# A change to a kernel

A Trainium2 kernel in raw Bass. Each change is traced through the code before it is run; then its result is given, and at the end why.

## The inputs

From the reference program:

~~~python
kernel_name = 'mk_adj_resnorm_d1_adj_768_e9c01b'
_drawn_inputs = setup_inputs
def setup_inputs(seed: int = 0):
    np.random.seed(seed)
    _w = jnp.asarray
    def _rec_inputs():
        import jax
        import jax.numpy as jnp
        _gk = jax.random.key(seed)
        x = -0.0001538 + 1 * jax.random.normal(jax.random.fold_in(_gk, 1), (128, 128, 768), jnp.float32)
        _a = jax.random.bernoulli(jax.random.fold_in(_gk, 2), 0.0625, (128, 128, 128))
        _af = _a.astype(jnp.float32)
        _af = _af * jax.random.uniform(jax.random.fold_in(_gk, 3), (128, 128, 128), jnp.float32, 0.05, 0.999992)
        adj = _af
        return x, adj
    x, adj = _rec_inputs()
    def _L0_gnn_setup():
        import jax, jax.numpy as jnp
        import numpy as np
        B, N, D, H = (8, 1024, 768, 12)
        HD = D // H
        def _split_heads(x):
            b, n, _ = x.shape
            return x.reshape(b, n, H, HD).transpose(0, 2, 1, 3)
        key = jax.random.key(seed)
        ks = jax.random.split(key, 10)
        input_graph = jax.random.normal(ks[0], (B, N, D), dtype=jnp.float32)
        u = jax.random.uniform(ks[1], (B, N, N), dtype=jnp.float32)
        keep = jax.random.uniform(ks[2], (B, N, N)) < 0.15
        adj = jnp.where(keep, u, 0.0)
        s = 1.0 / np.sqrt(D)
        Wq = jax.random.normal(ks[3], (D, D), dtype=jnp.float32) * s
        bq = jnp.zeros((D,), dtype=jnp.float32)
        Wk = jax.random.normal(ks[4], (D, D), dtype=jnp.float32) * s
        bk = jnp.zeros((D,), dtype=jnp.float32)
        Wv = jax.random.normal(ks[5], (D, D), dtype=jnp.float32) * s
        bv = jnp.zeros((D,), dtype=jnp.float32)
        beta = jnp.asarray(0.1, dtype=jnp.float32)
        return {'input_graph': input_graph, 'adj': adj, 'Wq': Wq, 'bq': bq, 'Wk': Wk, 'bk': bk, 'Wv': Wv, 'bv': bv, 'beta': beta}
    _L0_gnn_all = _L0_gnn_setup()
    _L0_gnn_in = {k: v for k, v in _L0_gnn_all.items() if k in ('Wq', 'bq', 'Wk', 'bk', 'Wv', 'bv', 'beta', )}
    del _L0_gnn_all
    return {
        "x": x,
        "adj": adj,
        "L0_gnn_Wq": _L0_gnn_in["Wq"],
        "L0_gnn_bq": _L0_gnn_in["bq"],
        "L0_gnn_Wk": _L0_gnn_in["Wk"],
        "L0_gnn_bk": _L0_gnn_in["bk"],
        "L0_gnn_Wv": _L0_gnn_in["Wv"],
        "L0_gnn_bv": _L0_gnn_in["bv"],
        "L0_gnn_beta": _L0_gnn_in["beta"],
    }
def setup_inputs(seed=0):
    import zlib
    import numpy as np
    out = dict(_drawn_inputs(seed))
    spreads = {'L0_gnn_bq': (0.0, 0.1), 'L0_gnn_bk': (0.0, 0.1), 'L0_gnn_bv': (0.0, 0.1)}
    factors = {}
    for name, (base, spread) in spreads.items():
        noise = np.random.default_rng([zlib.crc32(name.encode()), seed]).standard_normal(out[name].shape)
        drawn = base * np.exp(spread * noise) if base else spread * noise
        out[name] = jnp.asarray(drawn.astype(out[name].dtype))
    for name, factor in factors.items():
        out[name] = (out[name] * factor).astype(out[name].dtype)
    return out
~~~

## The kernel

This version passes the check below. Lines that stand in the diff are not repeated here, as marked.

~~~python
from contextlib import ExitStack
import concourse.bass as bass
from concourse import mybir
F32 = mybir.dt.float32
F32R = mybir.dt.float32r
ACT = mybir.ActivationFunctionType
ALU = mybir.AluOpType
AX = mybir.AxisListType
EPS = 1e-5
MASKED = -9000000000000000.0
def resnorm_attention(nc, x, adj, Wq, bq, Wk, bk, Wv, bv, beta, out):
    B, N, D = x.shape
    P = 128
    assert N == P and D % P == 0
    HD = 64
    HEADS = D // HD
    C = D // P
    PAIRS = HEADS // 2
    GB = 4
    GROUPS = B // GB
# ... lines 21 to 31 stand in the diff
    out_g = out.rearrange("(n g) r d -> n r g d", g=GB)
    adj_g = adj.rearrange("(n g) r k -> n r g k", g=GB)
    ctx = ExitStack()
    with ctx:
        def sb(name, shape, dt=F32):
            return ctx.enter_context(nc.sbuf_tensor(name, shape, dt))
        def sem(name):
            return ctx.enter_context(nc.semaphore(name))
        w_hi = sb("w_hi", [P, C, 3 * D], F32R)
        w_lo = sb("w_lo", [P, C, 3 * D], F32R)
        x_in = sb("x_in", [P, GB, D])
        xT_hi = sb("xT_hi", [P, C, ROWS], F32R)
        xT_lo = sb("xT_lo", [P, C, ROWS], F32R)
        y = sb("y", [P, GB, D])
        v = sb("v", [P, GB, HEADS, 2, HD], F32R)
        q_hi = sb("q_hi", [P, ROWS], F32R)
        q_lo = sb("q_lo", [P, ROWS], F32R)
        k_hi = sb("k_hi", [P, GB, 2, N], F32R)
        k_lo = sb("k_lo", [P, GB, 2, N], F32R)
        probs = sb("probs", [P, 2 * GB, N])
        pT_hi = sb("pT_hi", [P, GB, N], F32R)
        pT_lo = sb("pT_lo", [P, GB, N], F32R)
        mask = sb("mask", [P, GB, N])
        closed = sb("closed", [P, 2, N])
        ident = sb("ident", [P, P])
        bv_all = sb("bv_all", [P, D])
        bq_col = sb("bq_col", [P, PAIRS])
        bk_col = sb("bk_col", [P, PAIRS])
        beta_col = sb("beta_col", [P, 1])
        negmax = sb("negmax", [P, 2 * GB])
        rowsum = sb("rowsum", [P, 2 * GB])
        rinv = sb("rinv", [P, 2 * GB])
        stats = sb("stats", [P, GB, 2, 6])
        moments = sb("moments", [P, GB, 2])
        std = sb("std", [P, GB])
        rstd = sb("rstd", [P, GB])
# ... lines 68 to 77 stand in the diff
        small_loaded = sem("small_loaded")
        x_loaded = sem("x_loaded")
        adj_loaded = sem("adj_loaded")
        ident_zeroed = sem("ident_zeroed")
        ident_ready = sem("ident_ready")
        k_zeroed = sem("k_zeroed")
        bq_scaled = sem("bq_scaled")
        mask_step = sem("mask_step")
# ... lines 86 to 91 stand in the diff
        negmax_ready = sem("negmax_ready")
        exp_ready = sem("exp_ready")
        rinv_ready = sem("rinv_ready")
        probs_ready = sem("probs_ready")
        pT_ready = sem("pT_ready")
        pT_rounded = sem("pT_rounded")
        pT_split = sem("pT_split")
        attn_ready = sem("attn_ready")
        y_half = sem("y_half")
        y_added = sem("y_added")
        y_filled = sem("y_filled")
        y_free = sem("y_free")
        stats_done = sem("stats_done")
        var_ready = sem("var_ready")
        std_ready = sem("std_ready")
        rstd_ready = sem("rstd_ready")
        normed = sem("normed")
        waits_passed = sem("waits_passed")
        pieces = [(w, c, at) for w, at in ((Wv, 2 * D), (Wq, 0), (Wk, D)) for c in range(C)]
        def tile_of(i, k):
            return i * TILES + (FIRST_TILES + k)
        def halves(i, hp, half):
            return i * HALVES + (2 * hp + half + 1)
        def wait_alone(engine, semaphore, value):
            engine.wait_ge(semaphore, value)
            engine.sem_inc(waits_passed, 1)
        block = ctx.enter_context(nc.Block())
        @block.sync
        def _(sp):
            def load_x(i):
                sp.dma_start(x_in[:, :, :], x_g[i]).then_inc(x_loaded, 16)
            def load_adj(i):
                sp.dma_start(mask[:, :, :], adj_g[i]).then_inc(adj_loaded, 16)
            def store_y(i):
                wait_alone(sp, normed, i + 1)
                sp.dma_start(out_g[i], y[:, :, :]).then_inc(y_free, 16)
            load_x(0)
            for n, (w, c, _at) in enumerate(pieces):
                if n >= GB:
                    sp.wait_ge(w_split, n - GB + 1)
                sp.dma_start(y[:, n % GB, :], w[c * P:(c + 1) * P, :]).then_inc(w_loaded[n % GB], 16)
# ... lines 133 to 139 stand in the diff
                load_adj(i + 1)
                store_y(i)
            store_y(GROUPS - 1)
            sp.wait_ge(y_free, 16 * (GROUPS + 1))
        @block.gpsimd
        def _(pool):
            def make_mask(i):
                wait_alone(pool, adj_loaded, (i + 1) * 16)
                for r in range(GB // 2):
                    step = i * (3 * GB // 2) + 3 * r
                    part = mask[:, 2 * r:2 * r + 2, :]
                    pool.tensor_scalar(closed[:, :, :], part, 0.0, MASKED, ALU.is_le, ALU.mult).then_inc(mask_step, 1)
                    wait_alone(pool, mask_step, step + 1)
                    pool.tensor_scalar(part, part, beta_col[:, 0:1], None, ALU.mult).then_inc(mask_step, 1)
                    pool.wait_ge(mask_step, step + 2)
                    done = pool.tensor_tensor(part, part, closed[:, :, :], ALU.add)
                    done.then_inc(mask_step, 1)
                    wait_alone(pool, mask_step, step + 3)
                pool.sem_inc(mask_ready, 1)
            def fill_y(i):
                pool.wait_ge(y_free, i * 16 + 16)
                pool.wait_ge(x_loaded, i * 16 + 16)
                for g in range(GB):
                    done = pool.tensor_tensor(y[:, g, :], x_in[:, g, :], bv_all[:, :], ALU.add)
                done.then_inc(y_filled, 1)
            def normalise_probs(i, hp):
                for half in range(2):
                    pool.wait_ge(rinv_ready, halves(i, hp, half))
                    part = probs[:, half * GB:(half + 1) * GB, :]
                    scale = rinv[:, half * GB:(half + 1) * GB].unsqueeze(2).broadcast_to([P, GB, N])
                    pool.tensor_tensor(part, part, scale, ALU.mult).then_inc(probs_ready, 1)
            def group(i, last):
                normalise_probs(i, 0)
                fill_y(i)
                for hp in range(1, PAIRS):
                    normalise_probs(i, hp)
                if not last:
                    make_mask(i + 1)
            pool.dma_start(bv_all[:, :], bv.unsqueeze(0).broadcast_to([P, D])).then_inc(small_loaded, 16)
            pool.dma_start(beta_col[:, :], beta.unsqueeze(0).broadcast_to([P, 1])).then_inc(small_loaded, 16)
            pool.dma_start(bq_col[:, :], bq.rearrange("(n p) -> p n", p=P),
                           allow_slow_non_contiguous=True).then_inc(small_loaded, 16)
            pool.dma_start(bk_col[:, :], bk.rearrange("(n p) -> p n", p=P),
                           allow_slow_non_contiguous=True).then_inc(small_loaded, 16)
            pool.memset(ident[:, :], 0.0).then_inc(ident_zeroed, 1)
            pool.wait_ge(ident_zeroed, 1)
            pool.affine_select(out=ident[:, :], in_=ident[:, :], compare_op=ALU.not_equal, fill=1.0, base=0,
                               pattern=[[-1, P]], channel_multiplier=1).then_inc(ident_ready, 1)
            pool.memset(eps[:, :], EPS)
            pool.memset(k_hi[:, :, :, :].bitcast(F32), 0.0)
            pool.memset(k_lo[:, :, :, :].bitcast(F32), 0.0).then_inc(k_zeroed, 1)
            pool.wait_ge(small_loaded, 64)
            make_mask(0)
            with pool.Fori(0, GROUPS - 1) as i:
                group(i, False)
# ... lines 195 to 205 stand in the diff
                    pe.matmul(bank[:, :], hi, xT_lo[:, c, :], start=False, stop=False)
                    done = pe.matmul(bank[:, :], w_lo[:, c, at:at + P], xT_hi[:, c, :],
                                     start=False, stop=c == C - 1)
                if n == C:
# ... lines 210 to 217 stand in the diff
                    pe.matmul(bank[:, :VH], xT_hi[:, c, rows], w_hi[:, c, cols], start=c == 0, stop=False)
                    pe.matmul(bank[:, :VH], xT_hi[:, c, rows], w_lo[:, c, cols], start=False, stop=False)
# ... lines 220 to 231 stand in the diff
                pe.wait_ge(proj_lo, tile_of(i, Q_AT[hp] + 1) + 1)
                for g in range(GB):
                    to = score_ps[g // 2][:, (g % 2) * 2 * N:(g % 2 + 1) * 2 * N]
                    rows = slice(g * N, (g + 1) * N)
                    pe.matmul(to, q_hi[:, rows], k_hi[:, g, :, :], start=True, stop=False)
                    pe.matmul(to, q_hi[:, rows], k_lo[:, g, :, :], start=False, stop=False)
# ... lines 238 to 257 stand in the diff
            def group(i, last):
                for hp in range(PAIRS):
                    k = Q_AT[hp]
# ... lines 261 to 309 stand in the diff
            group(GROUPS - 1, True)
        @block.scalar
        def _(act):
            def q_rounded(i, hp):
                t = tile_of(i, Q_AT[hp])
# ... lines 315 to 321 stand in the diff
                act.wait_ge(proj_ready, tile_of(i, k) + 1)
# ... lines 323 to 355 stand in the diff
            def group(i, last):
                for hp in range(PAIRS):
                    if hp == PAIRS // 2:
                        for g in range(GB):
# ... lines 360 to 396 stand in the diff
                               scale=SCALE if at == 0 else 1.0).then_inc(w_rounded, 1)
# ... lines 398 to 404 stand in the diff
        @block.vector
        def _(dve):
# ... lines 407 to 453 stand in the diff
                dve.reciprocal(rinv[:, part], rowsum[:, part]).then_inc(rinv_ready, 1)
            def add_to_y(i, hp, half):
                if hp == 0 and half == 0:
# ... lines 457 to 463 stand in the diff
            def y_stats(i, half):
                dve.wait_ge(y_added, halves(i, PAIRS - 1, half))
                for g in (2 * half, 2 * half + 1):
                    for s in range(2):
                        done = dve.bn_stats(stats[:, g, s, :], y[:, g, s * (D // 2):(s + 1) * (D // 2)])
                done.then_inc(stats_done, 1)
            def layernorm(i):
                wait_alone(dve, stats_done, 2 * i + 2)
                for g in range(GB):
                    done = dve.bn_aggr(moments[:, g, :], stats[:, g, :, :].rearrange("p s k -> p (s k)"))
                done.then_inc(var_ready, 1)
                dve.wait_ge(std_ready, i + 1)
                dve.reciprocal(rstd[:, :], std[:, :]).then_inc(rstd_ready, 1)
                dve.wait_ge(rstd_ready, i + 1)
                for g in range(GB):
                    done = dve.tensor_scalar(y[:, g, :], y[:, g, :], moments[:, g, 0:1], rstd[:, g:g + 1],
                                             ALU.subtract, ALU.mult)
                done.then_inc(normed, 1)
            def group(i, last):
                for hp in range(PAIRS):
                    if hp == PAIRS // 2:
                        for g in range(GB):
# ... lines 486 to 497 stand in the diff
                    k_split(i, hp)
                    if hp >= 2:
# ... lines 500 to 544 stand in the diff
            for n, (_w, c, at) in enumerate(pieces):
                dve.wait_ge(w_rounded, n + 1)
                dve.scalar_tensor_tensor(w_lo[:, c, at:at + D], y[:, n % GB, :], SCALE if at == 0 else 1.0,
                                         w_hi[:, c, at:at + D].bitcast(F32), ALU.mult,
                                         ALU.subtract).then_inc(w_split, 1)
# ... lines 550 to 556 stand in the diff
_INS = ["x", "adj", "L0_gnn_Wq", "L0_gnn_bq", "L0_gnn_Wk", "L0_gnn_bk", "L0_gnn_Wv", "L0_gnn_bv", "L0_gnn_beta"]
def kernel(**inputs):
    import numpy as _np
    import concourse.bacc as _bacc
    from concourse import mybir as _mybir
    from concourse.bass_utils import run_bass_kernel_spmd as _run
    nc = _bacc.Bacc("TRN2", target_bir_lowering=False, num_devices=1)
    arrays, args = {}, []
    for name in _INS:
        a = _np.ascontiguousarray(inputs[name])
        if a.ndim == 0:
            a = a.reshape(1)
        arrays[f"in_{name}_dram"] = a
        args.append(nc.dram_tensor(f"in_{name}_dram", a.shape, _mybir.dt.from_np(a.dtype), kind="ExternalInput").ap())
    args.append(nc.dram_tensor("out_0_dram", inputs["x"].shape, _mybir.dt.from_np(_np.dtype("float32")),
                               kind="ExternalOutput").ap())
    resnorm_attention(nc, *args)
    r = _run(nc, [arrays], core_ids=[0])
    return r.results[0]["out_0_dram"]
~~~

## The check

Each version is built for the chip and then run in the instruction-level simulator with its race detector on. The run must end, and the outputs must be finite and agree with the reference within bounds. A version can fail by a data race, a semaphore race, a deadlock, NaN or inf, wrong values, a read of memory that it has not written, or a refusal by the build. The simulator fills memory that was never written with NaN and refuses most reads of bytes that still belong to an earlier tile. The race detector takes semaphore waits and drains, with what follows from them, as order. Queue order serves between TensorE's matmuls and transposes, except in the row-tile case below; on another engine it does not order a compute instruction's write after an earlier compute instruction's read, whatever the distance. It also counts as data races, when nothing orders them, two engines on one PSUM bank and 32-partition quadrant, reads included; two matmuls from different row tiles of one tiling mode into one bank and quadrant; and two Pool instructions in which different Q7 cores both read or both write the same 16 partitions, the cores being counted from each operand's start partition. A wait on an engine's compute instruction covers its earlier compute instructions. Most reads of SBUF or PSUM bytes last written under another tensor's name are refused, padding included.

## Change 1, to the kernel above

~~~diff
--- before.py
+++ after.py
@@ -21,11 +21,14 @@
     ROWS = GB * N
     VH = D // 2
     SCALE = HD ** -0.5
+    BANKS = 4
     Q_AT = [0, 2, 4, 4 + 2 + GB, 4 + 4 + GB, 4 + 6 + GB]
     V1_AT = 6
-    X_AT = 2 * PAIRS + GB
-    V0_AT = X_AT + 2 * GB
-    TILES = V0_AT + GB
+    NEXT_AT = 2 * PAIRS + GB
+    X_AT = [NEXT_AT, NEXT_AT + 2, NEXT_AT + 5, NEXT_AT + 8]
+    V0_AT = [NEXT_AT + 4, NEXT_AT + 7, NEXT_AT + 10, NEXT_AT + 11]
+    TILES = NEXT_AT + 3 * GB
+    assert TILES % BANKS == 0
     FIRST_TILES = 3 * GB
     HALVES = 2 * PAIRS
     x_g = x.rearrange("(n g) r d -> n r g d", g=GB)
@@ -68,10 +71,10 @@
         eps = sb("eps", [P, 1])
         def bank(name):
             return ctx.enter_context(nc.psum_tensor(name, [P, 512], F32))
-        proj_ps = [bank("proj_ps0"), bank("proj_ps1")]
+        proj_ps = [bank(f"proj_ps{n}") for n in range(BANKS)]
         score_ps = [bank("score_ps0"), bank("score_ps1")]
-        pT_ps = [bank("pT_ps0"), bank("pT_ps1")]
-        attn_ps = [bank("attn_ps0"), bank("attn_ps1")]
+        pT_ps = bank("pT_ps")
+        attn_ps = bank("attn_ps")
         w_loaded = [sem(f"w_loaded{s}") for s in range(GB)]
         w_rounded = sem("w_rounded")
         w_split = sem("w_split")
@@ -86,6 +89,7 @@
         mask_ready = sem("mask_ready")
         proj_ready = sem("proj_ready")
         proj_hi = sem("proj_hi")
+        k_first_hi = sem("k_first_hi")
         proj_lo = sem("proj_lo")
         scores_ready = sem("scores_ready")
         scores_masked = sem("scores_masked")
@@ -133,7 +137,7 @@
                 if n == 0:
                     load_adj(0)
             with sp.Fori(0, GROUPS - 1) as i:
-                wait_alone(sp, proj_ready, tile_of(i, V0_AT - TILES))
+                wait_alone(sp, proj_ready, tile_of(i, X_AT[-1] + 2 - TILES))
                 wait_alone(sp, y_filled, i + 1)
                 load_x(i + 1)
                 wait_alone(sp, scores_masked, halves(i, PAIRS - 1, 1))
@@ -195,11 +199,11 @@
             group(GROUPS - 1, True)
         @block.tensor
         def _(pe):
-            def project(i, k, at, first, n, m):
+            def project(i, k, at, n, m):
                 t = tile_of(i, k)
-                bank = proj_ps[k % 2]
+                bank = proj_ps[k % BANKS]
                 if m == 0:
-                    pe.wait_ge(proj_lo, t - 1)
+                    pe.wait_ge(proj_lo, t - BANKS + 1)
                 for c in range(m, n):
                     hi = w_hi[:, c, at:at + P]
                     pe.matmul(bank[:, :], hi, xT_hi[:, c, :], start=c == 0, stop=False)
@@ -210,8 +214,8 @@
                     done.then_inc(proj_ready, 1)
             def project_v(i, k, g, v_half):
                 t = tile_of(i, k)
-                bank = proj_ps[k % 2]
-                pe.wait_ge(proj_lo, t if k == V0_AT or k == V0_AT - TILES else t - 1)
+                bank = proj_ps[k % BANKS]
+                pe.wait_ge(proj_lo, t - BANKS + 1 if v_half else tile_of(i, X_AT[g] + 2))
                 cols = slice(2 * D + v_half * VH, 2 * D + (v_half + 1) * VH)
                 rows = slice(g * N, (g + 1) * N)
                 for c in range(C):
@@ -220,12 +224,13 @@
                     done = pe.matmul(bank[:, :VH], xT_lo[:, c, rows], w_hi[:, c, cols],
                                      start=False, stop=c == C - 1)
                 done.then_inc(proj_ready, 1)
-            def transpose_x(i, k, g, x_half, wait=True):
+            def transpose_x(i, g, x_half, wait=True):
+                k = X_AT[g] + x_half
                 if wait:
-                    pe.wait_ge(proj_lo, tile_of(i, k) - 1)
+                    pe.wait_ge(proj_lo, tile_of(i, k) - BANKS + 1)
                 for j in range(C // 2):
                     c = x_half * (C // 2) + j
-                    done = pe.transpose(proj_ps[k % 2][:, j * N:(j + 1) * N], x_in[:, g, c * P:(c + 1) * P],
+                    done = pe.transpose(proj_ps[k % BANKS][:, j * N:(j + 1) * N], x_in[:, g, c * P:(c + 1) * P],
                                         ident[:, :])
                 done.then_inc(proj_ready, 1)
             def scores(i, hp):
@@ -238,20 +243,18 @@
                     done = pe.matmul(to, q_lo[:, rows], k_hi[:, g, :, :], start=False, stop=True)
                     if g % 2 == 1:
                         done.then_inc(scores_ready, 1)
-            def transpose_probs(i, hp):
-                for half in range(2):
-                    pe.wait_ge(probs_ready, halves(i, hp, half))
-                    for j in range(GB):
-                        done = pe.transpose(pT_ps[half][:, j * N:(j + 1) * N], probs[:, half * GB + j, :],
-                                            ident[:, :])
-                    done.then_inc(pT_ready, 1)
+            def transpose_probs(i, hp, half):
+                pe.wait_ge(probs_ready, halves(i, hp, half))
+                for j in range(GB):
+                    done = pe.transpose(pT_ps[:, j * N:(j + 1) * N], probs[:, half * GB + j, :], ident[:, :])
+                done.then_inc(pT_ready, 1)
             def attend(i, hp, half):
                 pe.wait_ge(pT_split, halves(i, hp, half))
-                if hp > 0:
-                    pe.wait_ge(y_added, halves(i, hp - 1, half))
+                if hp > 0 or half > 0:
+                    pe.wait_ge(y_added, halves(i, hp, half) - 1)
                 for j in range(GB):
                     g, h = 2 * half + j // 2, 2 * hp + j % 2
-                    to = attn_ps[half][:, j * 2 * HD:(j + 1) * 2 * HD]
+                    to = attn_ps[:, j * 2 * HD:(j + 1) * 2 * HD]
                     pe.matmul(to, pT_hi[:, j, :], v[:, g, h, :, :], start=True, stop=False)
                     done = pe.matmul(to, pT_lo[:, j, :], v[:, g, h, :, :], start=False, stop=True)
                 done.then_inc(attn_ready, 1)
@@ -261,49 +264,62 @@
                     if hp == PAIRS // 2:
                         for g in range(GB):
                             project_v(i, V1_AT + g, g, 1)
-                    project(i, k, hp * P, True, C // 2, 0)
-                    if hp >= 2:
-                        transpose_probs(i, hp - 2)
-                    project(i, k, hp * P, True, C, C // 2)
+                    project(i, k, hp * P, C // 2, 0)
+                    if hp >= 2:
+                        transpose_probs(i, hp - 2, 0)
+                    project(i, k, hp * P, C, C // 2)
+                    if hp >= 2:
+                        attend(i, hp - 2, 0)
+                        transpose_probs(i, hp - 2, 1)
                     if hp >= 1:
                         scores(i, hp - 1)
-                    if hp >= 2:
-                        attend(i, hp - 2, 0)
-                    project(i, k + 1, D + hp * P, True, C, 0)
+                    project(i, k + 1, D + hp * P, C, 0)
                     if hp >= 2:
                         attend(i, hp - 2, 1)
                 if last:
-                    transpose_probs(i, PAIRS - 2)
+                    transpose_probs(i, PAIRS - 2, 0)
                     scores(i, PAIRS - 1)
                     attend(i, PAIRS - 2, 0)
+                    transpose_probs(i, PAIRS - 2, 1)
                     attend(i, PAIRS - 2, 1)
-                    transpose_probs(i, PAIRS - 1)
+                    transpose_probs(i, PAIRS - 1, 0)
                     attend(i, PAIRS - 1, 0)
+                    transpose_probs(i, PAIRS - 1, 1)
                     attend(i, PAIRS - 1, 1)
                     return
                 pe.wait_ge(x_loaded, i * 16 + 32)
-                between = [lambda: transpose_probs(i, PAIRS - 2), lambda: scores(i, PAIRS - 1),
-                           lambda: attend(i, PAIRS - 2, 0), lambda: attend(i, PAIRS - 2, 1)]
-                for g in range(GB):
-                    transpose_x(i, X_AT + 2 * g, g, 0)
-                    transpose_x(i, X_AT + 2 * g + 1, g, 1)
-                    between[g]()
-                project_v(i, V0_AT, 0, 0)
-                project_v(i, V0_AT + 1, 1, 0)
-                transpose_probs(i, PAIRS - 1)
-                project_v(i, V0_AT + 2, 2, 0)
+                transpose_x(i, 0, 0)
+                transpose_x(i, 0, 1)
+                transpose_probs(i, PAIRS - 2, 0)
+                scores(i, PAIRS - 1)
+                transpose_x(i, 1, 0)
+                attend(i, PAIRS - 2, 0)
+                transpose_probs(i, PAIRS - 2, 1)
+                transpose_x(i, 1, 1)
+                project_v(i, V0_AT[0], 0, 0)
+                transpose_x(i, 2, 0)
+                transpose_x(i, 2, 1)
+                attend(i, PAIRS - 2, 1)
+                project_v(i, V0_AT[1], 1, 0)
+                transpose_x(i, 3, 0)
+                transpose_x(i, 3, 1)
+                transpose_probs(i, PAIRS - 1, 0)
+                project_v(i, V0_AT[2], 2, 0)
                 attend(i, PAIRS - 1, 0)
-                project_v(i, V0_AT + 3, 3, 0)
+                transpose_probs(i, PAIRS - 1, 1)
+                project_v(i, V0_AT[3], 3, 0)
                 attend(i, PAIRS - 1, 1)
             pe.wait_ge(x_loaded, 16)
             pe.wait_ge(ident_ready, 1)
-            for g in range(GB):
+            for g in range(2):
                 for x_half in range(2):
-                    k = X_AT + 2 * g + x_half - TILES
-                    transpose_x(0, k, g, x_half, wait=g > 0)
+                    transpose_x(-1, g, x_half, wait=False)
             pe.wait_ge(w_split, C)
             for g in range(GB):
-                project_v(0, V0_AT + g - TILES, g, 0)
+                project_v(-1, V0_AT[g], g, 0)
+                if g + 2 < GB:
+                    transpose_x(-1, g + 2, 0)
+                    transpose_x(-1, g + 2, 1)
             pe.wait_ge(w_split, 3 * C)
             with pe.Fori(0, GROUPS - 1) as i:
                 group(i, False)
@@ -315,7 +331,7 @@
                 act.wait_ge(proj_ready, t + 1)
                 if hp > 0:
                     act.wait_ge(scores_ready, halves(i, hp - 1, 1))
-                act.activation(q_hi[:, :], proj_ps[Q_AT[hp] % 2][:, :], ACT.Identity,
+                act.activation(q_hi[:, :], proj_ps[Q_AT[hp] % BANKS][:, :], ACT.Identity,
                                bias=bq_col[:, hp:hp + 1]).then_inc(proj_hi, 1)
             def k_rounded(i, hp):
                 k = Q_AT[hp] + 1
@@ -323,33 +339,31 @@
                 for h in range(2):
                     part = slice(h * HD, (h + 1) * HD)
                     done = act.activation(k_hi[part, :, h, :],
-                                          proj_ps[k % 2][part, :].rearrange("p (g n) -> p g n", g=GB),
+                                          proj_ps[k % BANKS][part, :].rearrange("p (g n) -> p g n", g=GB),
                                           ACT.Identity, bias=bk_col[part, hp:hp + 1])
-                done.then_inc(proj_hi, 1)
+                    done.then_inc(proj_hi if h == 1 else k_first_hi, 1)
             def v_rounded(i, k, g, v_half):
                 act.wait_ge(proj_ready, tile_of(i, k) + 1)
                 heads = slice(v_half * HEADS // 2, (v_half + 1) * HEADS // 2)
-                act.activation(v[:, g, heads, 0, :], proj_ps[k % 2][:, :VH].rearrange("p (h d) -> p h d", d=HD),
+                act.activation(v[:, g, heads, 0, :], proj_ps[k % BANKS][:, :VH].rearrange("p (h d) -> p h d", d=HD),
                                ACT.Copy).then_inc(proj_hi, 1)
-            def x_rounded(i, k, g, x_half):
+            def x_rounded(i, g, x_half):
+                k = X_AT[g] + x_half
                 act.wait_ge(proj_ready, tile_of(i, k) + 1)
                 chunks = slice(x_half * C // 2, (x_half + 1) * C // 2)
                 act.activation(xT_hi[:, chunks, g * N:(g + 1) * N],
-                               proj_ps[k % 2][:, :C // 2 * N].rearrange("p (c n) -> p c n", n=N),
+                               proj_ps[k % BANKS][:, :C // 2 * N].rearrange("p (c n) -> p c n", n=N),
                                ACT.Copy).then_inc(proj_hi, 1)
             def pT_hi_of(i, hp, half):
                 act.wait_ge(pT_ready, halves(i, hp, half))
-                if half == 1:
-                    act.wait_ge(attn_ready, halves(i, hp, 0))
-                act.activation(pT_hi[:, :, :], pT_ps[half][:, :].rearrange("p (j n) -> p j n", n=N),
+                act.activation(pT_hi[:, :, :], pT_ps[:, :].rearrange("p (j n) -> p j n", n=N),
                                ACT.Copy).then_inc(pT_rounded, 1)
-            def exps(i, hp):
-                for half in range(2):
-                    act.wait_ge(negmax_ready, halves(i, hp, half))
-                    for j in range(half * GB, (half + 1) * GB):
-                        done = act.activation(probs[:, j, :], probs[:, j, :], ACT.Exp, bias=negmax[:, j:j + 1],
-                                              accum_out=rowsum[:, j:j + 1])
-                    done.then_inc(exp_ready, 1)
+            def exps(i, hp, half):
+                act.wait_ge(negmax_ready, halves(i, hp, half))
+                for j in range(half * GB, (half + 1) * GB):
+                    done = act.activation(probs[:, j, :], probs[:, j, :], ACT.Exp, bias=negmax[:, j:j + 1],
+                                          accum_out=rowsum[:, j:j + 1])
+                done.then_inc(exp_ready, 1)
             def stds(i):
                 act.wait_ge(var_ready, i + 1)
                 act.activation(std[:, :], moments[:, :, 1], ACT.Sqrt, bias=eps[:, 0:1]).then_inc(std_ready, 1)
@@ -360,37 +374,44 @@
                             v_rounded(i, V1_AT + g, g, 1)
                     if hp >= 2:
                         pT_hi_of(i, hp - 2, 0)
+                    if hp >= 2:
+                        pT_hi_of(i, hp - 2, 1)
                     q_rounded(i, hp)
-                    if hp >= 2:
-                        pT_hi_of(i, hp - 2, 1)
                     if hp >= 1:
-                        exps(i, hp - 1)
+                        exps(i, hp - 1, 0)
+                        exps(i, hp - 1, 1)
                     k_rounded(i, hp)
                 if last:
                     pT_hi_of(i, PAIRS - 2, 0)
                     pT_hi_of(i, PAIRS - 2, 1)
-                    exps(i, PAIRS - 1)
+                    exps(i, PAIRS - 1, 0)
+                    exps(i, PAIRS - 1, 1)
                     pT_hi_of(i, PAIRS - 1, 0)
                     pT_hi_of(i, PAIRS - 1, 1)
                     stds(i)
                     return
-                for g in range(GB):
-                    x_rounded(i, X_AT + 2 * g, g, 0)
-                    x_rounded(i, X_AT + 2 * g + 1, g, 1)
-                    if g == 0:
-                        pT_hi_of(i, PAIRS - 2, 0)
+                x_rounded(i, 0, 0)
+                x_rounded(i, 0, 1)
+                pT_hi_of(i, PAIRS - 2, 0)
+                x_rounded(i, 1, 0)
+                x_rounded(i, 1, 1)
+                exps(i, PAIRS - 1, 0)
                 pT_hi_of(i, PAIRS - 2, 1)
-                exps(i, PAIRS - 1)
-                v_rounded(i, V0_AT, 0, 0)
-                v_rounded(i, V0_AT + 1, 1, 0)
+                exps(i, PAIRS - 1, 1)
+                v_rounded(i, V0_AT[0], 0, 0)
+                x_rounded(i, 2, 0)
+                x_rounded(i, 2, 1)
+                v_rounded(i, V0_AT[1], 1, 0)
+                x_rounded(i, 3, 0)
+                x_rounded(i, 3, 1)
                 pT_hi_of(i, PAIRS - 1, 0)
-                v_rounded(i, V0_AT + 2, 2, 0)
+                v_rounded(i, V0_AT[2], 2, 0)
                 pT_hi_of(i, PAIRS - 1, 1)
-                v_rounded(i, V0_AT + 3, 3, 0)
+                v_rounded(i, V0_AT[3], 3, 0)
                 stds(i)
-            for g in range(GB):
+            for g in range(2):
                 for x_half in range(2):
-                    x_rounded(0, X_AT + 2 * g + x_half - TILES, g, x_half)
+                    x_rounded(-1, g, x_half)
             for n, (_w, c, at) in enumerate(pieces):
                 act.wait_ge(w_loaded[n % GB], 16 * (n // GB + 1))
                 act.activation(w_hi[:, c, at:at + D], y[:, n % GB, :], ACT.Copy,
@@ -398,7 +419,10 @@
             act.wait_ge(bq_scaled, 1)
             act.wait_ge(k_zeroed, 1)
             for g in range(GB):
-                v_rounded(0, V0_AT + g - TILES, g, 0)
+                v_rounded(-1, V0_AT[g], g, 0)
+                if g + 2 < GB:
+                    x_rounded(-1, g + 2, 0)
+                    x_rounded(-1, g + 2, 1)
             with act.Fori(0, GROUPS - 1) as i:
                 group(i, False)
             group(GROUPS - 1, True)
@@ -407,47 +431,52 @@
             def q_split(i, hp):
                 t = tile_of(i, Q_AT[hp])
                 dve.wait_ge(proj_hi, t + 1)
-                dve.scalar_tensor_tensor(q_lo[:, :], proj_ps[Q_AT[hp] % 2][:, :], bq_col[:, hp:hp + 1],
+                dve.scalar_tensor_tensor(q_lo[:, :], proj_ps[Q_AT[hp] % BANKS][:, :], bq_col[:, hp:hp + 1],
                                          q_hi[:, :].bitcast(F32), ALU.add, ALU.subtract).then_inc(proj_lo, 1)
             def k_split(i, hp):
                 k = Q_AT[hp] + 1
-                dve.wait_ge(proj_hi, tile_of(i, k) + 1)
                 for h in range(2):
+                    if h == 0:
+                        dve.wait_ge(k_first_hi, i * PAIRS + (hp + 1))
+                    else:
+                        dve.wait_ge(proj_hi, tile_of(i, k) + 1)
                     part = slice(h * HD, (h + 1) * HD)
                     done = dve.scalar_tensor_tensor(k_lo[part, :, h, :],
-                                                    proj_ps[k % 2][part, :].rearrange("p (g n) -> p g n", g=GB),
+                                                    proj_ps[k % BANKS][part, :].rearrange("p (g n) -> p g n", g=GB),
                                                     bk_col[part, hp:hp + 1], k_hi[part, :, h, :].bitcast(F32),
                                                     ALU.add, ALU.subtract)
                 done.then_inc(proj_lo, 1)
             def v_split(i, k, g, v_half):
                 dve.wait_ge(proj_hi, tile_of(i, k) + 1)
                 heads = slice(v_half * HEADS // 2, (v_half + 1) * HEADS // 2)
-                dve.tensor_tensor(v[:, g, heads, 1, :], proj_ps[k % 2][:, :VH].rearrange("p (h d) -> p h d", d=HD),
+                dve.tensor_tensor(v[:, g, heads, 1, :], proj_ps[k % BANKS][:, :VH].rearrange("p (h d) -> p h d", d=HD),
                                   v[:, g, heads, 0, :].bitcast(F32), ALU.subtract).then_inc(proj_lo, 1)
-            def x_split(i, k, g, x_half):
+            def x_split(i, g, x_half):
+                k = X_AT[g] + x_half
                 dve.wait_ge(proj_hi, tile_of(i, k) + 1)
                 chunks = slice(x_half * C // 2, (x_half + 1) * C // 2)
                 rows = slice(g * N, (g + 1) * N)
                 dve.tensor_tensor(xT_lo[:, chunks, rows],
-                                  proj_ps[k % 2][:, :C // 2 * N].rearrange("p (c n) -> p c n", n=N),
+                                  proj_ps[k % BANKS][:, :C // 2 * N].rearrange("p (c n) -> p c n", n=N),
                                   xT_hi[:, chunks, rows].bitcast(F32), ALU.subtract).then_inc(proj_lo, 1)
             def pT_lo_of(i, hp, half):
                 dve.wait_ge(pT_rounded, halves(i, hp, half))
-                dve.tensor_tensor(pT_lo[:, :, :], pT_ps[half][:, :].rearrange("p (j n) -> p j n", n=N),
+                dve.tensor_tensor(pT_lo[:, :, :], pT_ps[:, :].rearrange("p (j n) -> p j n", n=N),
                                   pT_hi[:, :, :].bitcast(F32), ALU.subtract).then_inc(pT_split, 1)
-            def mask_scores(i, hp):
-                if hp == 0:
+            def mask_scores(i, hp, half):
+                if hp == 0 and half == 0:
                     dve.wait_ge(mask_ready, i + 1)
-                for half in range(2):
-                    dve.wait_ge(scores_ready, halves(i, hp, half))
-                    part = probs[:, half * GB:(half + 1) * GB, :]
-                    of_graph = mask[:, 2 * half:2 * half + 2, :].unsqueeze(2).broadcast_to([P, 2, 2, N])
-                    dve.tensor_tensor(part.rearrange("p (g h) n -> p g h n", h=2),
-                                      score_ps[half][:, :].rearrange("p (g h n) -> p g h n", h=2, n=N),
-                                      of_graph, ALU.add).then_inc(scores_masked, 1)
-                    dve.wait_ge(scores_masked, halves(i, hp, half))
-                    dve.tensor_reduce(negmax[:, half * GB:(half + 1) * GB], part, AX.X, ALU.max,
-                                      negate=True).then_inc(negmax_ready, 1)
+                if hp > 0:
+                    dve.wait_ge(pT_ready, halves(i, hp - 1, half))
+                dve.wait_ge(scores_ready, halves(i, hp, half))
+                part = probs[:, half * GB:(half + 1) * GB, :]
+                of_graph = mask[:, 2 * half:2 * half + 2, :].unsqueeze(2).broadcast_to([P, 2, 2, N])
+                dve.tensor_tensor(part.rearrange("p (g h) n -> p g h n", h=2),
+                                  score_ps[half][:, :].rearrange("p (g h n) -> p g h n", h=2, n=N),
+                                  of_graph, ALU.add).then_inc(scores_masked, 1)
+                dve.wait_ge(scores_masked, halves(i, hp, half))
+                dve.tensor_reduce(negmax[:, half * GB:(half + 1) * GB], part, AX.X, ALU.max,
+                                  negate=True).then_inc(negmax_ready, 1)
             def invert_sums(i, hp, half):
                 dve.wait_ge(exp_ready, halves(i, hp, half))
                 part = slice(half * GB, (half + 1) * GB)
@@ -457,7 +486,7 @@
                     dve.wait_ge(y_filled, i + 1)
                 dve.wait_ge(attn_ready, halves(i, hp, half))
                 to = y[:, 2 * half:2 * half + 2, hp * P:(hp + 1) * P].rearrange("p g (h d) -> p g h d", h=2)
-                parts = attn_ps[half][:, :].rearrange("p (g h s d) -> p s g h d", g=2, h=2, s=2)
+                parts = attn_ps[:, :].rearrange("p (g h s d) -> p s g h d", g=2, h=2, s=2)
                 dve.tensor_tensor(to, parts[:, 0], to, ALU.add).then_inc(y_half, 1)
                 dve.wait_ge(y_half, halves(i, hp, half))
                 dve.tensor_tensor(to, parts[:, 1], to, ALU.add).then_inc(y_added, 1)
@@ -486,12 +515,13 @@
                             v_split(i, V1_AT + g, g, 1)
                     if hp >= 2:
                         pT_lo_of(i, hp - 2, 0)
+                    if hp >= 2:
+                        add_to_y(i, hp - 2, 0)
+                        pT_lo_of(i, hp - 2, 1)
                     if hp >= 1:
-                        mask_scores(i, hp - 1)
+                        mask_scores(i, hp - 1, 0)
+                        mask_scores(i, hp - 1, 1)
                     q_split(i, hp)
-                    if hp >= 2:
-                        pT_lo_of(i, hp - 2, 1)
-                        add_to_y(i, hp - 2, 0)
                     if hp >= 1:
                         invert_sums(i, hp - 1, 0)
                         invert_sums(i, hp - 1, 1)
@@ -500,45 +530,51 @@
                         add_to_y(i, hp - 2, 1)
                 if last:
                     pT_lo_of(i, PAIRS - 2, 0)
-                    mask_scores(i, PAIRS - 1)
+                    mask_scores(i, PAIRS - 1, 0)
+                    mask_scores(i, PAIRS - 1, 1)
+                    add_to_y(i, PAIRS - 2, 0)
                     pT_lo_of(i, PAIRS - 2, 1)
-                    add_to_y(i, PAIRS - 2, 0)
                     add_to_y(i, PAIRS - 2, 1)
                     invert_sums(i, PAIRS - 1, 0)
                     invert_sums(i, PAIRS - 1, 1)
                     pT_lo_of(i, PAIRS - 1, 0)
+                    add_to_y(i, PAIRS - 1, 0)
                     pT_lo_of(i, PAIRS - 1, 1)
-                    add_to_y(i, PAIRS - 1, 0)
                     y_stats(i, 0)
                     add_to_y(i, PAIRS - 1, 1)
                     y_stats(i, 1)
                     layernorm(i)
                     return
-                for g in range(GB):
-                    x_split(i, X_AT + 2 * g, g, 0)
-                    x_split(i, X_AT + 2 * g + 1, g, 1)
-                    if g == 0:
-                        pT_lo_of(i, PAIRS - 2, 0)
+                pT_lo_of(i, PAIRS - 2, 0)
+                x_split(i, 0, 0)
+                x_split(i, 0, 1)
+                mask_scores(i, PAIRS - 1, 0)
+                x_split(i, 1, 0)
+                mask_scores(i, PAIRS - 1, 1)
+                x_split(i, 1, 1)
+                add_to_y(i, PAIRS - 2, 0)
                 pT_lo_of(i, PAIRS - 2, 1)
-                mask_scores(i, PAIRS - 1)
-                add_to_y(i, PAIRS - 2, 0)
+                invert_sums(i, PAIRS - 1, 0)
+                v_split(i, V0_AT[0], 0, 0)
+                invert_sums(i, PAIRS - 1, 1)
+                x_split(i, 2, 0)
+                x_split(i, 2, 1)
                 add_to_y(i, PAIRS - 2, 1)
-                v_split(i, V0_AT, 0, 0)
-                invert_sums(i, PAIRS - 1, 0)
-                invert_sums(i, PAIRS - 1, 1)
-                v_split(i, V0_AT + 1, 1, 0)
+                v_split(i, V0_AT[1], 1, 0)
+                x_split(i, 3, 0)
+                x_split(i, 3, 1)
                 pT_lo_of(i, PAIRS - 1, 0)
-                v_split(i, V0_AT + 2, 2, 0)
+                v_split(i, V0_AT[2], 2, 0)
+                add_to_y(i, PAIRS - 1, 0)
                 pT_lo_of(i, PAIRS - 1, 1)
-                add_to_y(i, PAIRS - 1, 0)
                 y_stats(i, 0)
-                v_split(i, V0_AT + 3, 3, 0)
+                v_split(i, V0_AT[3], 3, 0)
                 add_to_y(i, PAIRS - 1, 1)
                 y_stats(i, 1)
                 layernorm(i)
-            for g in range(GB):
+            for g in range(2):
                 for x_half in range(2):
-                    x_split(0, X_AT + 2 * g + x_half - TILES, g, x_half)
+                    x_split(-1, g, x_half)
             dve.wait_ge(small_loaded, 64)
             dve.tensor_scalar(bq_col[:, :], bq_col[:, :], SCALE, None, ALU.mult).then_inc(bq_scaled, 1)
             dve.wait_ge(bq_scaled, 1)
@@ -550,7 +586,10 @@
             dve.wait_ge(w_split, len(pieces))
             dve.sem_inc(y_free, 16)
             for g in range(GB):
-                v_split(0, V0_AT + g - TILES, g, 0)
+                v_split(-1, V0_AT[g], g, 0)
+                if g + 2 < GB:
+                    x_split(-1, g + 2, 0)
+                    x_split(-1, g + 2, 1)
             with dve.Fori(0, GROUPS - 1) as i:
                 group(i, False)
             group(GROUPS - 1, True)
~~~

### Trace

1. The hunks, in order.
   - Constants: `BANKS = 4`, `NEXT_AT`, and lists for `X_AT` and `V0_AT`.
   - PSUM: four `proj_ps`, one `pT_ps`, one `attn_ps`.
   - New semaphore `k_first_hi`.
   - SP: a new value for the `proj_ready` wait before `load_x`.
   - PE: `project`, `project_v` and `transpose_x` use `k % BANKS` and new `proj_lo` waits. `transpose_probs` takes a half. `attend` has a new `y_added` wait. The group tail and the prologue are reordered.
   - ACT: `k_rounded` increments twice, `pT_hi_of` loses its `attn_ready` wait, `exps` takes a half, and the order changes.
   - DVE: `k_split` waits per half, `mask_scores` takes a half and gains a `pT_ready` wait, and order and prologue change.

2. Numbers. PAIRS=6, C=6, GB=4, so NEXT_AT=16, X_AT=[16,18,21,24], V0_AT=[20,23,26,27], TILES=28. Q and K tiles take 0..5 and 10..15, and V1 takes 6..9. The x pairs take 16-17, 18-19, 21-22 and 24-25. Each index from 0 to 27 occurs once, and 28 % 4 = 0, so bank `k % 4` continues across groups. PSUM is 4+2+1+1 = 8 banks, which fits exactly.

3. Does each engine visit the tiles in index order? The PE tail runs 16, 17, 18, 19, 20, 21, 22, 23, 24, 25, 26, 27. ACT runs x0, x1, v20, x2, v23, x3, v26, v27. DVE does the same. The prologue does x0, x1, then v20, x2, v23, x3, v26, v27, with `tile_of(-1, k)` = k-16, so t=0..11, which matches FIRST_TILES=12. The counts agree.

4. Bank reuse needs tile t-4 split, that is `proj_lo` >= t-3. `project`, `transpose_x` and v_half 1 wait for exactly that. v_half 0 waits for `tile_of(i, X_AT[g] + 2)`: v20 waits for 18 (needs 17), v23 for 20 (needs 20), v26 for 23 (needs 23), v27 for 26 (needs 24). Both the bank and the x data are covered. The first four prologue transposes skip the wait and use four distinct banks. Prologue x2 has t=5 and waits for 2.

5. Does `project(i+1, 0)` read unfinished xT? Its own wait reaches only index 24 of the preceding tiles. PE already waited in v27 for `proj_lo` >= index 26, so x3 is split. Overwriting xT is ordered too: `x_rounded` waits for the transpose's `proj_ready`, which covers all earlier matmuls on PE.

6. SP refills `x_in` after `proj_ready` >= `tile_of(i, -2)` = 28i+10. For i=0 that is 10. Prologue x3's second half is t=9, count 10, so all reads have ended. The `y_filled` wait covers Pool's read.

7. `pT_ps` is single. The writer `transpose_probs(i, hp, 1)` always follows `attend(i, hp, 0)`, which waited `pT_split(hp,0)`. DVE's read is then done, and ACT's as well, since `pT_lo_of` waits `pT_rounded`. `transpose_probs(hp,0)` follows `attend(hp-1,1)` in the loop and in both tails. The removed `attn_ready` wait in `pT_hi_of` protected `pT_hi` from overwrite; now `pT_ready(hp,1)` comes from PE after `attend(hp,0)` and covers it. `pT_lo` is covered through `pT_rounded`.

8. `attn_ps` is single. `y_added >= halves - 1` means the preceding add has finished. `attend(i,0,0)` has no such wait: does it race with `add_to_y(i-1,5,1)`? It waits `pT_split(i,0,0)`, and `pT_lo_of(i,0,0)` comes later on DVE than that add. A wait covers the engine's earlier instructions, so the order holds.

9. `probs`. In the tails `scores(i,5)` precedes `transpose_probs(i,4,1)`, so `scores_ready` alone would leave `mask_scores(5,1)` racing with that transpose. The added `dve.wait_ge(pT_ready, halves(i, hp - 1, half))` orders it: for hp=5, half=1 it waits for 12i+10, the (4,1) transpose. For hp=0 the scores follow `transpose_probs(i-1,5,1)` on PE. `rinv` is protected likewise, since Pool's multiply precedes that transpose through `probs_ready`. `negmax` and `rowsum` are protected by `invert_sums(hp-1)` preceding `mask_scores(hp)`. `score_ps` reuse follows `k_split(hp)`, which comes after the previous masks.

10. `k_first_hi` counts 6i+hp+1, one increment per `k_rounded`, from ACT only. DVE's first half reads partitions 0..63 of the bank while ACT may read 64..127. Is that a bank conflict? The Trainium skill's PSUM page states that different quadrants of one bank may be accessed together, and the halves cover quadrants 0-1 and 2-3. DVE's reads of `k_hi` are on the same disjoint partitions. The write of `k_lo` follows ACT's wait for the K tile's `proj_ready`, which is later on PE than `scores(hp-1)`. `scores(hp)` waits for the second half's `proj_lo`, which covers the first. `k_zeroed` is waited on ACT beforehand.

11. `v`. V0 tiles write heads 0..5. Attends still pending are pairs 4 and 5, heads 8..11; pair 2 ended in iteration hp=4. V1 tiles write heads 6..11 after the previous group's last attend on PE. Both are ordered by `proj_ready`.

12. Deadlock in a middle trip, hp=2..5. DVE does `pT_lo(hp-2,0)`, `add(hp-2,0)`, `pT_lo(hp-2,1)`, then the masks. PE supplies transpose, attend, transpose, scores in that order. ACT does both pT roundings before `q_rounded`, which waits for scores that need only the previous `k_split`. At hp=2, `add_to_y(0,0)` waits `y_filled`; Pool needs only `rinv` of pair 0, given in iteration 1, and the previous store. No cycle appears.

13. Deadlock in the nonlast tail. PE x0 waits for 13 and 14, both met. `pT_lo(4,0)` needs ACT after x0 only. `mask(5,1)` needs `transpose_probs(4,1)`, which needs `attend(4,0)`, which needs `pT_split(4,0)` and `add(3,1)`, both earlier. ACT takes `exps(5,0)` after x1; `mask(5,0)` precedes it on DVE without needing x1. x22 waits for 19, met by `x_split(1,0)`. `attend(4,1)` needs `add(4,0)` and `pT_lo(4,1)`, both before `x_split(2,0)`. v23 waits for 20, and x24 and x25 wait for 21 and 22. `attend(5,0)` needs `add(4,1)`, and v27 needs `x_split(3,1)`; both come earlier on DVE. All complete.

14. Last group. PE does tp(4,0), scores(5), attend(4,0), tp(4,1), attend(4,1). DVE's two masks precede `add(4,0)`, while PE needs only `add(3,1)` to reach tp(4,1). ACT's second rounding does not need exps. The closing pair alternates add and attend, and `y_stats(i,0)` follows `add(5,0)`. Complete.

15. Prologue. PE waits `w_split` C after four transposes. ACT and DVE round all pieces without needing PE, then take v20, x2 and onward in PE's order. `tile_of(-1, ...)` values are nonnegative.

16. Weighing. No fault was found. The riskiest access is the `probs` overwrite in the tail, closed by `dve.wait_ge(pT_ready, halves(i, hp - 1, half))`; next is the split K bank, closed by disjoint quadrants. Numerics are unchanged and the same tile count feeds each semaphore. The forecast is that this version passes.

Verdict before the run: it passes the check (chance of passing: 88 in 100).

### Result

The version passed the check.

## Why change 1 passed

A near version failed with a data race:

~~~text
RaceCondition: Single-core race (core 0)
WRITE(probs) without proper synchronization with prior op READ(probs) which is PE instruction #223, but this WRITE is only synchronized with PE instructions through #214.
Prior Instruction I-573 :  PE Matmult wait:S[probs_ready]>=R[PE_tmp_570] out=[dt.float32@pT_ps_set:[[512, 128], [1, 128]]] in=[dt.float32@ident_set:[[128, 128], [1, 128]], dt.float32@probs_set+512:[[1024, 128], [1, 128]]] start_tensor_calc=True stop_tensor_calc=True is_transpose=True tile_size=(128, 128) tile_position=(0, 0) 
[cut]
~~~

From that version to this one (the hunks that bear on the fault; 3 others are left out):

~~~diff
--- before.py
+++ after.py
@@ -269,9 +269,9 @@
                         transpose_probs(i, hp - 2, 0)
                     project(i, k, hp * P, C, C // 2)
+                    if hp >= 2:
+                        attend(i, hp - 2, 0)
+                        transpose_probs(i, hp - 2, 1)
                     if hp >= 1:
                         scores(i, hp - 1)
-                    if hp >= 2:
-                        attend(i, hp - 2, 0)
-                        transpose_probs(i, hp - 2, 1)
                     project(i, k + 1, D + hp * P, C, 0)
                     if hp >= 2:
@@ -467,4 +467,6 @@
                 if hp == 0 and half == 0:
                     dve.wait_ge(mask_ready, i + 1)
+                if hp > 0:
+                    dve.wait_ge(pT_ready, halves(i, hp - 1, half))
                 dve.wait_ge(scores_ready, halves(i, hp, half))
                 part = probs[:, half * GB:(half + 1) * GB, :]
~~~

The easiest place to break is the overwrite of `probs` by `mask_scores` while PE still transposes the previous pair. `scores_ready` orders that write only behind PE work up to `scores`.

In the non-last tail the order is `scores(i, PAIRS - 1)`, `attend(i, PAIRS - 2, 0)`, `transpose_probs(i, PAIRS - 2, 1)`, so `scores_ready` does not cover the transpose. The last tail has the same gap. The line `dve.wait_ge(pT_ready, halves(i, hp - 1, half))` closes it. For `hp` 5, half 1, it waits for 12i+10, the increment of exactly that transpose.

The near version lacked this wait and also issued `scores(i, hp - 1)` before `transpose_probs(i, hp - 2, 1)` in the loop body. Its message names a PE transpose reading `probs_set+512`; 512 is 4 × 128, the start of half 1. The write was synchronised with PE only through #214, while the read is #223. The writer is not named; it is likely `mask_scores(i, hp - 1, 1)`.

In the passing loop body `scores` now follows the transpose, so `scores_ready` covers it there too and the new wait is a second guard. A version with only one of the two edits is not run. The rule comes from the check and the message: a write after another engine's read needs a wait that covers that read.

On a chip. No chip run of this version is shown, and a pass in the simulator leaves that open.

The trace in hindsight. The forecast was right. Step 9 decided it: it found `scores(i,5)` ahead of `transpose_probs(i,4,1)` and closed it with the new wait, count 12i+10.

Step 12, "scores that need only the previous k_split": on PE they also stand behind `attend(i, hp - 2, 0)` and `transpose_probs(i, hp - 2, 1)`, which wait on `pT_split`, `y_added` and `probs_ready`. Also in step 12, "Pool needs only `rinv` of pair 0 ... and the previous store": `fill_y` also waits for `x_loaded`.

Step 14, "PE needs only `add(3,1)` to reach tp(4,1)": `attend(4,0)` also waits for `pT_split(4,0)`.

All of these waits are met earlier, so no cycle follows. The pass settles the deadlock doubts and step 10's split K bank in the simulator.

To carry over. When a semaphore from one PE instruction also guards a buffer that other PE instructions read, and the PE order changes, check in the loop body and in each tail that every such read is issued before the signalling instruction or has its own wait.
